# A change to a kernel

A Trainium2 kernel in raw Bass. Each change is traced through the code before it is run; then its result is given, and at the end why.

## The inputs

The reference program's inputs, by name, type and shape:

~~~text
x: float32 [2, 1024, 256]
cond_1024: float32 [2, 256]
L0_cond_w_q: float32 [256, 256]
L0_cond_b_q: float32 [256]
L0_cond_w_k: float32 [256, 256]
L0_cond_b_k: float32 [256]
L0_cond_w_v: float32 [256, 256]
L0_cond_b_v: float32 [256]
L0_cond_w_o: float32 [256, 256]
L0_cond_b_o: float32 [256]
L0_cond_w_f1: float32 [256, 1024]
L0_cond_b_f1: float32 [1024]
L0_cond_w_f2: float32 [1024, 256]
L0_cond_b_f2: float32 [256]
L0_cond_w_ada: float32 [256, 1536]
L0_cond_b_ada: float32 [1536]
~~~

## The kernel

This version passes the check below. Parts that the changes do not touch are left out, as marked.

~~~python
import math
from contextlib import ExitStack
import numpy as np
import concourse.bass as bass
from concourse import mybir
F32 = mybir.dt.float32
F16 = mybir.dt.float16
I32 = mybir.dt.int32
ALU = mybir.AluOpType
ACT = mybir.ActivationFunctionType
AX_X = mybir.AxisListType.X
P = 128
B, S, D, H, FF = 2, 1024, 256, 16, 1024
HD = D // H
KD = D // P
KF = FF // P
TILES = B * S // P
TB = TILES // B
CH = 2
# ... lines 20 to 26 left out
UT = QW // P
LAYER_UNITS = TILES // UT
EPS = 1e-7
EPS2 = EPS * EPS
MAX_TANH = float(np.float32(1.0 - 1e-5))
A = math.atanh(MAX_TANH)
# ... lines 33 to 35 left out
assert C * C > H and A * A / math.sqrt(HD) < 60
SH1, SC1, G1, SH2, SC2, G2 = range(6)
def _atanh_series():
    w = (0.5 - 0.5 * np.cos(np.pi * (np.arange(2000) + 0.5) / 2000)) / 9
    fit = np.polynomial.chebyshev.Chebyshev.fit(w, np.arctanh(np.sqrt(w)) / np.sqrt(w), 4)
    return [float(c) for c in fit.convert(kind=np.polynomial.Polynomial).coef]
ATANH = _atanh_series()
def group(g):
    n = H // HG
# ... lines 45 to 48 left out
ORDER = key_tile_order()
LAST = [ORDER.index((g, KT - 1)) for g in range(GROUPS)]
STAGES = [(g, *part) for part in ((0, 4), (4, 6), (6, KT)) for g in range(2)] + \
    [(g, 0, KT) for g in range(2, GROUPS)]
def timeline():
    fill = {}
# ... lines 55 to 61 stand in the diff
    out += [("uT", 1), ("za", 1), ("zv", 1), ("zb", 1), ("foldF", 0), ("qkT", 0), ("qkT", 1)]
    out += [("split", 1), ("parts", 1), ("foldF", 1), ("foldB", 0)]
    out += [("uT", 2), ("za", 2), ("zv", 2), ("zb", 2), ("qkT", 2), ("qkT", 3)]
    out += [("stage", 0), ("stage", 1), ("sums_zero", 0)]
    put(0, ("split", 2))
    put(4, ("parts", 2))
    put(6, ("uT", 3))
    put(7, ("za", 3))
    put(8, ("zv", 3))
    put(9, ("zb", 3))
    put(10, ("qkT", 4))
    put(11, ("qkT", 5), ("stage", 2), ("stage", 3))
    put(12, ("split", 3))
    put(14, ("parts", 3))
    put(21, ("qkT", 6))
# ... lines 77 to 82 stand in the diff
        put(n + QKT_STEPS[0], ("qkT", 2 * c))
        put(n + QKT_STEPS[1], ("qkT", 2 * c + 1))
    def layers(v, n, d):
        for kind, later in LAYER_STEPS:
            m = {"oT": 2, "y": 2, "u2T": 2, "ff": UT}.get(kind, 1)
            for i in range(m):
                put(n + (later + i * (2 if kind == "ff" else 1)) * d, (kind, m * v + i))
    for v, n in enumerate(LAYERS_AT):
        layers(v, n, LAYERS_PACE)
    layers(LAYER_UNITS - 1, UNITS + 8, 1)
    for n in range(UNITS):
        out.append(("exp", n))
        if n % KTU == KTU - 1 and n >= 2 * KTU - 1:
            out.append(("sums", n // KTU - 1))
        for g in range(GROUPS):
            if n == KTU * LAST[g] + 5:
                out.append(("acc", g))
# ... lines 100 to 109 left out
PROJ_STEPS = (("u", 0), ("u_sq", 2), ("uT", 4), ("za", 6), ("zv", 8), ("zb", 9), ("split", 11), ("parts", 14))
QKT_STEPS = (20, 22)
LAYER_STEPS = (("oT", 0), ("y", 2), ("gy", 4), ("mid", 7), ("mid_tanh", 9), ("x1", 10), ("x1_norm", 14),
               ("x1_rstd", 18), ("u2", 21), ("u2_norm", 24), ("u2T", 24), ("ff", 26), ("end", 33), ("end_y", 36),
               ("end_norm", 39), ("end_tanh", 42))
LAYERS_AT = (74, 138, 202)
LAYERS_PACE = 1.2
TIMELINE = timeline()
SCORES, SUMS = 2, 6
def bank_of(kind, n):
    early = n < 2 if kind == "zb" else n < 4
    return {
        "ada": lambda: SUMS + 1 if n == 0 else SCORES + n - 1, "uT": lambda: 0, "za": lambda: 1, "zv": lambda: 0,
        "zb": lambda: SUMS + 1 if early else 1, "foldT": lambda: SUMS, "foldF": lambda: SUMS,
        "foldB": lambda: SUMS, "qT": lambda: SCORES + 2 * (n % 2) if early else 0,
# ... lines 125 to 130 stand in the diff
        keys = {"qkT": ("kT", "qT")}.get(kind, (kind,))
        if kind in ("ada", "uT", "za", "zv", "zb", "foldT", "foldF", "foldB", "qkT", "accT", "oT", "y", "u2T", "ff"):
            for key in keys:
                bank = bank_of(key, n)
                at[key, n] = (bank, count[bank])
                count[bank] += 1
    return at, count
BANK_USE, BANK_USES = uses_of_banks()
def build(nc, x, cond_t, w_ada, b_ada, w_qkv, b_qkv, w_o, b_o, w_f1, b_f1, b_f1_cols, w_f2, b_f2, out):
    with ExitStack() as ctx:
        def sb(name, shape, dt=F32):
            return ctx.enter_context(nc.sbuf_tensor(name, shape, dt))
        def sem(name):
            return ctx.enter_context(nc.semaphore(name))
        x_sb = sb("x_sb", [P, TILES, D])
        qT = sb("qT", [P, B, H // 2, S], F16)
        kT = sb("kT", [P, B, H // 2, S], F16)
        kz = sb("kz", [P, 2, HG, S], F16)
        v1 = sb("v1", [P, TILES, H, HD + 1])
        probs = sb("probs", [P, RING, HG, QW])
        attn0 = sb("attn0", [P, TB, D])
        accT = sb("accT", [P, QW])
        wo_sb = sb("wo_sb", [P, KD, D])
        fg = sb("fg", [P, KD, 2 * D])
        fg_row = sb("fg_row", [P, 2 * D])
        wqkv_sb = sb("wqkv_sb", [P, KD, 3 * D])
        bqkv_sb = sb("bqkv_sb", [P, 3 * D])
        bo_sb = sb("bo_sb", [P, D])
        b2_sb = sb("b2_sb", [P, D])
        mods = sb("mods", [P, B, 6, D])
        identf = sb("identf", [P, P])
# ... lines 162 to 168 stand in the diff
        sq = proj[:, 2560:4096].rearrange("p (t n) -> p t n", t=CH)
        q_parts = proj[:, 2560:3584].bitcast(F16).rearrange("p (h s e) -> p h s e", s=4, e=HD)
        k_parts = proj[:, 3584:4608].bitcast(F16).rearrange("p (h s e) -> p h s e", s=4, e=HD)
        q_used = qT[:].bitcast(F32)[:, 0, :, 0:D]
        y_sb, x1 = q_used[:, 0:UT], q_used[:, UT:2 * UT]
        u2 = lay[:, 0]
        tT = lay[:, 1].rearrange("p t (k m) -> p t k m", k=KD)
        gz = lay[:, 1]
# ... lines 177 to 181 left out
        u_batch = k_later[:, 0:TB * D].rearrange("p (t d) -> p t d", d=D)
        bada_sb = k_later[:, TB * D:TB * D + 6 * D]
        w1_sb = attn0[:].rearrange("p t d -> p (t d)").rearrange("p (k n) -> p k n", k=KD)
        attn1 = kT[:, 0].rearrange("p h s -> p (h s)").bitcast(F32)[:, 0:TB * D].rearrange("p (t d) -> p t d", d=D)
        attn = [attn0[:], attn1]
        dump = mods[:, 0, SH1:SC1 + 1]
        def u_of(c):
            return u_batch[:, CH * c:CH * (c + 1)] if CH * c < TB else u_two
        at = [0]
        def cols(n):
            at[0] += n
            return small[:, at[0] - n:at[0]]
        stats = cols(2 * TILES).rearrange("p (t s) -> p t s", s=2)
        x_n2, x_rstd, b1_n2 = cols(TILES), cols(TILES), cols(1)
        cols(1)
        cond_sb = cols(KD * B).rearrange("p (k b) -> p k b", k=KD)
        b1c_sb = cols(KF)
        bn = cols(6 * TB).rearrange("p (t s) -> p t s", s=6)
        rowt = [cols(TB) for _ in range(11)]
        usq, ru, clip_t = cols(TB), cols(TB), cols(TB)
        W3 = CH * 3 * (H + 1)
        ss, rn, split_t = cols(W3), cols(W3), cols(W3)
        rden = cols(UT * HG).rearrange("p (t h) -> p t h", h=HG)
# ... lines 205 to 211 stand in the diff
        acc_ps = ctx.enter_context(nc.psum_tensor("acc_ps", [P, 2, QW], F32))
        banks = [wk_ps[:, 0], wk_ps[:, 1], sc_ps[:, 0, 0], sc_ps[:, 0, 1], sc_ps[:, 1, 0], sc_ps[:, 1, 1],
                 acc_ps[:, 0], acc_ps[:, 1]]
        ld_x = [sem(f"ld_x{i}") for i in range(4)]
        ld_cond, ld_bada = sem("ld_cond"), sem("ld_bada")
        ld_ada = [sem(f"ld_ada{i}") for i in range(3)]
        ld_qkv, ld_bqkv, ld_o, ld_bo = sem("ld_qkv"), sem("ld_bqkv"), sem("ld_o"), sem("ld_bo")
        ld_f1, ld_f2, ld_b1, ld_b1c, ld_b2 = sem("ld_f1"), sem("ld_f2"), sem("ld_b1"), sem("ld_b1c"), sem("ld_b2")
        consts = sem("consts")
        bank_full = [sem(f"bank{i}_full") for i in range(8)]
        bank_free = [sem(f"bank{i}_free") for i in range(8)]
        u_ready = sem("u_ready")
        usq_ready = sem("usq_ready")
        zsq_ready = sem("zsq_ready")
        parts_ready = sem("parts_ready")
        kz_ready = [sem(f"kz{i}_ready") for i in range(6)]
        values_ready = sem("values_ready")
        sums_zeroed = sem("sums_zeroed")
        scores_ready = sem("scores_ready")
        probs_ready = sem("probs_ready")
        sums_done = sem("sums_done")
        acc_ready = sem("acc_ready")
        gy_ready = sem("gy_ready")
        ysq_ready = sem("ysq_ready")
        u2_ready, u2sq_ready = sem("u2_ready"), sem("u2sq_ready")
# ... lines 237 to 242 stand in the diff
            bank, use = BANK_USE[key, n]
            eng.wait_ge(bank_full[bank], use + 1)
            return banks[bank], bank_free[bank]
        def drained(eng, key, n):
            bank, use = BANK_USE[key, n]
# ... lines 248 to 253 stand in the diff
            for i in range(2):
                sp.dma_start(x_sb[:, 4 * i:4 * i + 4], x[:, 4 * i:4 * i + 4]).then_inc(ld_x[i], 16)
            for i in range(3):
                sp.dma_start(ada_sb[:, :, 512 * i:512 * (i + 1)], w_ada[:, :, 512 * i:512 * (i + 1)]
                             ).then_inc(ld_ada[i], 16)
# ... lines 259 to 261 left out
            for i in range(2, 4):
                sp.dma_start(x_sb[:, 4 * i:4 * i + 4], x[:, 4 * i:4 * i + 4]).then_inc(ld_x[i], 16)
            sp.dma_start(wo_sb[:], w_o).then_inc(ld_o, 16)
            for kind, n in TIMELINE:
                if kind == "stage":
                    g, t0, t1 = STAGES[n]
                    b, _, hg = group(g)
# ... lines 269 to 272 left out
                    for t in range(t0, t1):
                        drained(sp, "kT", TB * b + t)
                    for odd in range(2):
                        rows = slice(64 * odd, 64 * odd + 64)
                        sp.dma_start(kz[rows, g % 2, odd::2, P * t0:P * t1],
                                     kT[rows, b, 2 * hg:2 * hg + 2, P * t0:P * t1]).then_inc(kz_sem(n), 16)
                elif kind == "end_tanh":
                    sp.wait_ge(out_ready, n + 1)
                    sp.dma_start(out[:, UT * n:UT * (n + 1)], u2).then_inc(stored, 16)
            sp.wait_ge(stored, 16 * LAYER_UNITS)
        @block.gpsimd
        def _(pool):
            n = 0
            for t in (identf, ident):
                pool.memset(t[:], 0.0).then_inc(pool_chain, 1)
                n += 1
                pool.wait_ge(pool_chain, n)
                pool.affine_select(out=t[:], in_=t[:], compare_op=ALU.not_equal, fill=1.0, base=0,
# ... lines 291 to 296 stand in the diff
            act.dma_start(bqkv_sb[:], b_qkv.partition_broadcast(P)).then_inc(ld_bqkv, 16)
            act.dma_start(b1c_sb, b_f1_cols).then_inc(ld_b1c, 16)
            act.dma_start(b1_sb, b_f1.partition_broadcast(P)).then_inc(ld_b1, 16)
            act.dma_start(bo_sb[:], b_o.partition_broadcast(P)).then_inc(ld_bo, 16)
            act.dma_start(b2_sb[:], b_f2.partition_broadcast(P)).then_inc(ld_b2, 16)
            def square(a, junk, total):
                return act.activation(junk, a, ACT.Square, accum_out=total)
            def copy(o, key, n):
# ... lines 305 to 307 left out
                if len(o.shape) == 3:
                    bank = bank.rearrange("p (h m) -> p h m", m=o.shape[2])
                act.activation(o, bank, ACT.Copy).then_inc(freed, 1)
            chain = 0
            tanhs = 0
            for kind, n in TIMELINE:
                if kind == "u_all":
                    for t in range(TB):
                        act.wait_ge(u_ready, t + 1)
                        square(u_batch[:, t], lay[:, t // UT, t % UT], usq[:, t:t + 1]).then_inc(usq_ready, 1)
                elif kind == "u_sq":
                    act.wait_ge(u_ready, CH * (n + 1))
                    for t in range(CH):
                        square(u_two[:, t], sq[:, 0, D * t:D * (t + 1)], usq[:, t:t + 1]).then_inc(usq_ready, 1)
# ... lines 322 to 327 left out
                elif kind == "foldB":
                    copy(fg_row[:], kind, n)
                    act.wait_ge(ld_b1, 16)
                    square(b1_sb, b1_sb, b1_n2).then_inc(b1sq_ready, 1)
                elif kind == "split":
                    for t in range(CH):
                        drained(act, ("zv", "zb")[t], n)
                        act.activation(sq[:, t], z[:, t], ACT.Square).then_inc(zsq_ready, 1)
                elif kind == "qkT" and n < TB:
                    copy(kT[:, 0, :, P * n:P * (n + 1)], "kT", n)
                    copy(qT[:, 0, :, P * n:P * (n + 1)], "qT", n)
                elif kind == "exp":
# ... lines 340 to 343 left out
                    act.activation(probs[:, kt % RING, 2 * (n % 2):2 * (n % 2) + 2], sc_ps[:, n % 2],
                                   ACT.Exp, scale=1.0 / math.sqrt(HD)).then_inc(probs_ready, 1)
                elif kind == "mid":
                    act.wait_ge(gy_ready, 2 * n + 1)
                    if n:
                        act.wait_ge(stored, 16 * n)
                    for i, (a, total) in enumerate(((y_sb, s1), (x1, s2))):
                        for t in range(UT):
                            last = square(a[:, t], (u2, gz)[i][:, t], total[:, t:t + 1])
                    last.then_inc(ysq_ready, 1)
# ... lines 354 to 360 stand in the diff
                    for i, (a, total) in enumerate(((y_sb, s1), (gz, s2))):
                        for t in range(UT):
                            if i:
                                act.wait_ge(act_chain, chain - UT + 1 + t)
                            last = square(a[:, t], u2[:, t], total[:, t:t + 1])
                            if not i:
                                last.then_inc(act_chain, 1)
                                chain += 1
                    last.then_inc(ysq_ready, 1)
                elif kind in ("mid_tanh", "end_tanh"):
                    tanhs += 1
                    act.wait_ge(norm_ready, tanhs)
                    act.activation(tanh_out, tanh_in, ACT.Tanh).then_inc(tanh_ready, 1)
        @block.tensor
        def _(pe):
# ... lines 376 to 391 left out
            for kind, n in TIMELINE:
# ... lines 393 to 419 left out
                elif kind == "uT":
                    bank, filled = take(kind, n)
                    pe.wait_ge(u_ready, CH * (n + 1))
                    if n == 0:
                        pe.wait_ge(consts, 4)
                    turn(bank, [u_of(n)[:, t] for t in range(CH)]).then_inc(filled, 1)
                elif kind == "za":
                    if n == 0:
                        pe.wait_ge(ld_qkv, 16)
                    drained(pe, "uT", n)
# ... lines 430 to 440 left out
                elif kind == "qkT":
                    pe.wait_ge(parts_ready, n // CH + 1)
# ... lines 443 to 464 left out
                elif kind == "sums":
                    g, kt = ORDER[n]
                    b, _, hg = group(g)
# ... lines 468 to 472 left out
                    if g in (0, GROUPS // 2) and kt % CH == 0:
                        pe.wait_ge(values_ready, (TB * b + kt) // CH + 1)
# ... lines 475 to 485 left out
                elif kind == "oT":
                    drained(pe, "accT", (H // HG) * (n // 2 + 1) - 1)
                    bank, filled = take(kind, n)
                    turn(bank, [attn[2 * n // TB][:, (2 * n + t) % TB] for t in range(2)]).then_inc(filled, 1)
                elif kind == "y":
                    if n == 0:
                        pe.wait_ge(ld_o, 16)
                    drained(pe, "oT", n)
# ... lines 494 to 498 left out
                elif kind == "u2T":
                    pe.wait_ge(u2_ready, n // 2 + 1)
                    bank, filled = take(kind, n)
                    turn(bank, [u2[:, 2 * (n % 2) + t] for t in range(2)]).then_inc(filled, 1)
                elif kind == "ff":
                    if n == 0:
                        drained(pe, "foldB", 0)
                    drained(pe, "u2T", n // 2)
                    bank, filled = take(kind, n)
# ... lines 508 to 543 stand in the diff
                link(dve.reciprocal(q, om))
                link(stt(q, n, 1.0, q, ALU.add, ALU.mult))
                link(ts(e2.bitcast(I32), q.bitcast(I32), 0x7F800000, ALU.bitwise_and))
                mark(ts(p1, e2, 1.0, ALU.add))
                mark(ts(m1, e2, -1.0, ALU.mult, 1.0, ALU.add))
                link(ts(q.bitcast(I32), e2.bitcast(I32), 23, ALU.logical_shift_right))
                mark(tt(num, n, p1, ALU.mult))
                mark(tt(den, n, m1, ALU.mult))
                link(ts(q, q.bitcast(I32), 127.0, ALU.subtract, math.log(2.0) / 2, ALU.mult))
                mark(tt(num, num, m1, ALU.add))
                link(tt(den, den, p1, ALU.add))
                link(dve.reciprocal(den, den))
                link(tt(num, num, den, ALU.mult))
                link(tt(den, num, num, ALU.mult))
                link(ts(om, den, ATANH[-1], ALU.mult))
# ... lines 559 to 565 stand in the diff
                link(tt(t1, mean, mean, ALU.mult))
# ... lines 567 to 594 stand in the diff
                    if t < w:
                        first.append(mark(stt(o(t), rows(t), st(t), scale, ALU.subtract, ALU.mult)))
                    if t:
                        after(first[t - 1])
                        row = stt(o(t - 1), o(t - 1), rstd(t - 1), shift, ALU.mult, ALU.add)
                        if each or t == w:
# ... lines 601 to 629 stand in the diff
            dve.wait_ge(ld_bada, 16)
            for part in (SC1, SC2):
                mark(ts(bada_sb[:, D * part:D * (part + 1)], bada_sb[:, D * part:D * (part + 1)], 1.0, ALU.add))
            for i in range(2):
# ... lines 634 to 642 stand in the diff
                       bada_sb[:, 512 * (n % 3):512 * (n % 3 + 1)], ALU.add).then_inc(freed, 1)
                elif kind == "x_stats":
                    for i in range(2 * n, 2 * n + 2):
                        dve.wait_ge(ld_x[i], 16)
# ... lines 647 to 668 stand in the diff
                elif kind in ("za", "zv", "zb"):
                    if n == 0:
                        dve.wait_ge(ld_bqkv, 16)
                    t0 = CH * n if CH * n < TB else 0
                    bank, freed = full(dve, kind, n)
# ... lines 674 to 679 stand in the diff
                        mark(stt(z[:, 0, 2 * D:], bank[:, 0:D], ru[:, t0:t0 + 1], bqkv_sb[:, 2 * D:],
                                 ALU.mult, ALU.add))
                        stt(z[:, 1, 2 * D:], bank[:, D:2 * D], ru[:, t0 + 1:t0 + 2], bqkv_sb[:, 2 * D:],
                            ALU.mult, ALU.add).then_inc(freed, 1)
                    else:
                        stt(z[:, 1, 0:2 * D], bank, ru[:, t0 + 1:t0 + 2], bqkv_sb[:, 0:2 * D],
                            ALU.mult, ALU.add).then_inc(freed, 1)
                elif kind == "split":
                    if n:
                        dve.wait_ge(values_ready, n)
                    nh = CH * 3 * H
                    for t in range(CH):
                        dve.wait_ge(zsq_ready, CH * n + t + 1)
                        link(dve.tensor_reduce(ss[:, 3 * H * t:3 * H * (t + 1)],
# ... lines 694 to 705 stand in the diff
                                  f[:, t, 0:2 * H].unsqueeze(2).to_broadcast([P, 2 * H, HD]), ALU.mult))
                          for t in range(CH)]
                    his = []
                    for t in range(CH):
                        after(qk[t])
                        for s, parts in ((0, q_parts), (1, k_parts)):
                            his.append(mark(dve.tensor_copy(
                                parts[:, H * t:H * (t + 1), 0],
                                z[:, t, D * s:D * (s + 1)].rearrange("p (h e) -> p h e", e=HD))))
                    los = []
                    for t in range(CH):
                        for s, parts, lo in ((0, q_parts, 2), (1, k_parts, 1)):
                            after(his[2 * t + s])
                            los.append(mark(tt(parts[:, H * t:H * (t + 1), lo],
                                               z[:, t, D * s:D * (s + 1)].rearrange("p (h e) -> p h e", e=HD),
                                               parts[:, H * t:H * (t + 1), 0], ALU.subtract)))
                    mark(dve.tensor_copy(q_parts[:, :, 1], q_parts[:, :, 0]))
# ... lines 723 to 733 stand in the diff
                        dve.tensor_copy(dst[:, 1, :, P * (n - TB):P * (n - TB + 1)],
                                        bank.bitcast(F16).rearrange("p (h m) -> p h m", m=P)).then_inc(freed, 1)
                elif kind == "sums_zero":
                    for i in range(SUMS, 8):
                        dve.wait_ge(bank_free[i], BANK_USES[i])
# ... lines 739 to 744 left out
                elif kind == "accT":
# ... lines 746 to 748 left out
                    link(dve.reciprocal(rden, rows[:, :, :, HD]))
                    o = attn[b][:, UT * qh:UT * (qh + 1), HG * HD * hg:HG * HD * (hg + 1)]
                    tt(o.rearrange("p t (h e) -> p t h e", e=HD), rows[:, :, :, 0:HD],
                       rden.unsqueeze(3).to_broadcast([P, UT, HG, HD]), ALU.mult).then_inc(freed, 1)
# ... lines 753 to 756 left out
                elif kind == "y":
                    if n == 0:
                        dve.wait_ge(ld_bo, 16)
                    bank, freed = full(dve, kind, n)
                    mark(stt(y_sb[:, 2 * (n % 2)], bank[:, 0:D], 1.0 / C, bo_sb[:], ALU.mult, ALU.add))
                    stt(y_sb[:, 2 * (n % 2) + 1], bank[:, D:], 1.0 / C, bo_sb[:], ALU.mult, ALU.add).then_inc(freed, 1)
                elif kind == "gy":
                    drained(dve, "y", 2 * n + 1)
# ... lines 765 to 780 stand in the diff
                        xa[t] = mark(stt(x1[:, t], x1[:, t], b_[:, t:t + 1], y_sb[:, t], ALU.mult, ALU.add))
                    after(xa[-1])
# ... lines 783 to 824 stand in the diff
                    for t in range(UT):
                        after(rows[t])
                        rows[t] = mark(stt(y_sb[:, t], y_sb[:, t], r2[:, t:t + 1], gz[:, t], ALU.mult, ALU.add))
# ... lines 828 to 842 stand in the diff
                        after(xa[t])
                        last = stt(u2[:, t], gz[:, t], b_[:, t:t + 1], y_sb[:, t], ALU.mult, ALU.add)
# ... lines 845 to 850 stand in the diff
    import concourse.bacc as bacc
    from concourse.bass_utils import run_bass_kernel_spmd
    def rows(w):
        w = np.asarray(w)
        return np.ascontiguousarray(w.reshape(-1, P, w.shape[-1]).transpose(1, 0, 2))
# ... lines 856 to 858 left out
    arrays = {
        "in_x": rows(np.asarray(x).reshape(B * S, D)),
# ... lines 861 to 877 left out
~~~

## The check

Each version is built for the chip and then run in the instruction-level simulator with its race detector on. The run must end, and the outputs must be finite and agree with the reference within bounds. A version can fail by a data race, a semaphore race, a deadlock, NaN or inf, wrong values, a read of memory that it has not written, or a refusal by the build. The simulator fills memory that was never written with NaN and refuses most reads of bytes that still belong to an earlier tile.

## Change 1, to the kernel above

~~~diff
--- before.py
+++ after.py
@@ -55,7 +55,7 @@
     def put(unit, *jobs):
         for job in jobs:
             fill.setdefault(int(unit), []).append(job)
-    out = [("ada", 0), ("ada_add", 0)] + [("ada", i) for i in range(1, 6)] + [("u_all", 0)]
+    out = [("ada", 0), ("ada_add", 0)] + [("ada", i) for i in range(1, 6)] + [("x_rstd", 0), ("u_all", 0)]
     out += [("uT", 0), ("za", 0), ("zv", 0), ("zb", 0)] + [("ada_add", i) for i in range(1, 6)]
     out += [("split", 0), ("parts", 0)]
     out += [("foldT", i) for i in range(4)]
@@ -77,6 +77,7 @@
     put(22, ("qkT", 7), ("stage", 4), ("stage", 5))
     put(23, ("x_stats", 1))
     put(25, ("x_norm", 1))
+    put(29, ("x_rstd", 1))
     for c, n in zip(range(TB // CH, TILES // CH), PROJ_AT):
         for kind, later in PROJ_STEPS:
             put(n + later, (kind, c))
@@ -125,6 +126,7 @@
         "kT": lambda: SCORES + 1 + 2 * (n % 2) if early else 1, "accT": lambda: n % 2,
         "oT": lambda: n % 2, "y": lambda: n % 2, "u2T": lambda: n % 2, "ff": lambda: n % 2,
     }[kind]()
+TOKEN_STEPS = ("x_rstd", "u_all", "u_sq", "x1_rstd", "mid", "mid_tanh", "u2_norm", "end", "end_norm", "end_tanh")
 def uses_of_banks():
     at, count = {}, [0] * 8
     for kind, n in TIMELINE:
@@ -162,7 +164,7 @@
         ident = sb("ident", [P, P], F16)
         proj = sb("proj", [P, 4608])
         lay = sb("lay", [P, 2, UT, D])
-        small = sb("small", [P, 664])
+        small = sb("small", [P, 696])
         u_two = proj[:, 0:512].rearrange("p (t d) -> p t d", t=CH)
         uT = proj[:, 512:1024].rearrange("p (t k m) -> p t k m", t=CH, k=KD)
         z = proj[:, 1024:2560].rearrange("p (t n) -> p t n", t=CH)
@@ -205,7 +207,7 @@
         s12, rs12, ts12 = cols(2 * UT), cols(2 * UT), cols(2 * UT)
         s1, s2, r_, r_s2 = s12[:, 0:UT], s12[:, UT:], rs12[:, 0:UT], rs12[:, UT:]
         s3, n_, al, y2, p_, a_, b_, t_, n2_1, rstd1, r2, usq2, d1, d2, r1 = (cols(UT) for _ in range(15))
-        tanh_in, tanh_out = cols(UT), cols(UT)
+        tanh_in, tanh_out, clip2_t = cols(UT), cols(UT), cols(UT)
         st1 = cols(2 * UT).rearrange("p (t s) -> p t s", s=2)
         wk_ps = ctx.enter_context(nc.psum_tensor("wk_ps", [P, 2, 512], F32))
         sc_ps = ctx.enter_context(nc.psum_tensor("sc_ps", [P, 2, 2, QW], F32))
@@ -237,6 +239,13 @@
         norm_ready, tanh_ready = sem("norm_ready"), sem("tanh_ready")
         out_ready, stored = sem("out_ready"), sem("stored")
         b1sq_ready = sem("b1sq_ready")
+        logs_ready = sem("logs_ready")
+        rstd_ready = sem("rstd_ready")
+        ru_ready = sem("ru_ready")
+        heads_ready = sem("heads_ready")
+        dots_ready = sem("dots_ready")
+        ab_ready = sem("ab_ready")
+        r2_ready, r1_ready = sem("r2_ready"), sem("r1_ready")
         dve_chain, pool_chain, act_chain = sem("dve_chain"), sem("pool_chain"), sem("act_chain")
         block = ctx.enter_context(nc.Block())
         def full(eng, key, n):
@@ -248,6 +257,79 @@
             eng.wait_ge(bank_free[bank], use + 1)
         def kz_sem(stage):
             return kz_ready[stage if stage < 6 else STAGES[stage][0] % 2]
+        def on_pool(kind, n):
+            return (kind in ("x_rstd", "u_sq") and n > 0
+                    or kind in TOKEN_STEPS and kind not in ("x_rstd", "u_all", "u_sq") and n < LAYER_UNITS - 1)
+        def token_step(work, kind, n):
+            eng, mark, link, ts, mul, add = work.eng, work.mark, work.link, work.ts, work.mul, work.add
+            def mobius_norm():
+                link(ts(s12, s12, EPS2, ALU.max))
+                work.rsqrt(rs12, s12, ts12)
+                mark(ts(r_, r_, A, ALU.mult, 1.0, ALU.min))
+                link(mul(n_, s2, r_s2))
+                mul(tanh_in, n_, r_).then_inc(norm_ready, 1)
+            def mobius_factors(x2, tanhs):
+                mark(ts(b_, x2, -1.0, ALU.mult, 1.0, ALU.add))
+                mark(ts(p_, s3, 2.0, ALU.mult))
+                eng.wait_ge(tanh_ready, tanhs)
+                link(mul(al, tanh_out, r_s2))
+                mark(mul(y2, al, al))
+                mark(mul(p_, p_, al))
+                link(mul(b_, b_, al))
+                mark(mul(y2, y2, s2))
+                link(ts(p_, p_, 1.0, ALU.add))
+                mark(add(a_, p_, y2))
+                link(mul(t_, x2, y2))
+                link(add(t_, t_, p_))
+                ts(t_, t_, EPS, ALU.max).then_inc(ab_ready, 1)
+            if kind in ("x_rstd", "x1_rstd"):
+                eng.wait_ge(logs_ready, n + 1 if kind == "x_rstd" else B + n + 1)
+                st, rstd = ((stats[:, TB * n:TB * (n + 1)], x_rstd[:, TB * n:TB * (n + 1)]) if kind == "x_rstd"
+                            else (st1, rstd1))
+                w = st.shape[1]
+                t2, s = rowt[1][:, 0:w], rowt[3][:, 0:w]
+                t1, t0 = rowt[0][:, 0:w], rowt[2][:, 0:w]
+                link(mul(s, s, t2))
+                link(mul(t1, s, s))
+                link(mul(t1, t1, st[:, :, 1]))
+                link(ts(t1, t1, 1e-6, ALU.add))
+                work.rsqrt(t2, t1, t0)
+                mul(rstd, s, t2).then_inc(rstd_ready, 1)
+            elif kind in ("u_all", "u_sq"):
+                w = TB if kind == "u_all" else CH
+                eng.wait_ge(usq_ready, TB if kind == "u_all" else CH * (n + 1))
+                if kind == "u_sq":
+                    drained(eng, "zb", n - 1)
+                work.clip(ru[:, 0:w], usq[:, 0:w], clip_t[:, 0:w]).then_inc(ru_ready, 1)
+            elif kind == "mid":
+                eng.wait_ge(ysq_ready, 2 * n + 1)
+                mobius_norm()
+            elif kind == "mid_tanh":
+                eng.wait_ge(dots_ready, 3 * n + 1)
+                mobius_factors(x_n2[:, UT * n:UT * (n + 1)], 2 * n + 1)
+            elif kind == "u2_norm":
+                eng.wait_ge(u2sq_ready, n + 1)
+                work.clip(r2, usq2, clip2_t).then_inc(r2_ready, 1)
+            elif kind == "end":
+                eng.wait_ge(r2_ready, n + 1)
+                eng.wait_ge(dots_ready, 3 * n + 2)
+                drained(eng, "ff", UT * n + UT - 1)
+                mark(mul(d2, d2, r2))
+                link(mul(clip2_t, r2, r2))
+                mark(mul(d1, d1, clip2_t))
+                link(ts(d2, d2, 2.0, ALU.mult))
+                link(add(d1, d1, d2))
+                if n == 0:
+                    eng.wait_ge(b1sq_ready, 1)
+                link(ts(d1, d1, b1_n2, ALU.add))
+                link(work.clip(r1, d1, clip2_t))
+                mul(r2, r1, r2).then_inc(r1_ready, 1)
+            elif kind == "end_norm":
+                eng.wait_ge(ysq_ready, 2 * n + 2)
+                mobius_norm()
+            elif kind == "end_tanh":
+                eng.wait_ge(dots_ready, 3 * n + 3)
+                mobius_factors(n2_1, 2 * n + 2)
         @block.sync
         def _(sp):
             sp.dma_start(cond_sb, cond_t).then_inc(ld_cond, 16)
@@ -291,6 +373,20 @@
                                    pattern=[[-1, P]], channel_multiplier=1).then_inc(consts, 1)
             pool.memset(v1[:, :, :, HD:HD + 1], 1.0).then_inc(consts, 1)
             pool.memset(kz[:].bitcast(F32), 0.0).then_inc(consts, 1)
+            work = Work(pool, pool_chain, pool=True)
+            work.count = n
+            for kind, n in TIMELINE:
+                if on_pool(kind, n):
+                    token_step(work, kind, n)
+                elif kind == "parts":
+                    pool.wait_ge(heads_ready, n + 1)
+                    f = ss[:, 0:CH * 3 * H].rearrange("p (t h) -> p t h", t=CH)
+                    values = [work.tt(v1[:, CH * n + t, :, 0:HD],
+                                      z[:, t, 2 * D:3 * D].rearrange("p (h e) -> p h e", e=HD),
+                                      f[:, t, 2 * H:3 * H].unsqueeze(2).to_broadcast([P, H, HD]), ALU.mult)
+                              for t in range(CH)]
+                    work.mark(values[0])
+                    values[1].then_inc(values_ready, 1)
         @block.scalar
         def _(act):
             act.dma_start(bada_sb, b_ada.partition_broadcast(P)).then_inc(ld_bada, 16)
@@ -354,7 +450,7 @@
                 elif kind == "u2_norm":
                     act.wait_ge(u2_ready, n + 1)
                     for t in range(UT):
-                        last = square(u2[:, t], gz[:, t], usq2[:, t:t + 1])
+                        last = square(u2[:, t], y_sb[:, t], usq2[:, t:t + 1])
                     last.then_inc(u2sq_ready, 1)
                 elif kind == "end_norm":
                     act.wait_ge(gy_ready, 2 * n + 2)
@@ -508,36 +604,20 @@
                     product(bank, lambda k: tT[:, n % UT, k], lambda k: fg[:, k]).then_inc(filled, 1)
         @block.vector
         def _(dve):
-            count = [0]
-            def mark(ins):
-                count[0] += 1
-                ins.then_inc(dve_chain, 1)
-                return count[0]
-            def after(n):
-                dve.wait_ge(dve_chain, n)
-            def link(ins):
-                after(mark(ins))
-            def tt(o, a, b, op):
-                return dve.tensor_tensor(o, a, b, op)
-            def ts(o, a, s1, op1, s2=None, op2=None):
-                if op2 is None:
-                    return dve.tensor_scalar(o, a, s1, None, op1)
-                return dve.tensor_scalar(o, a, s1, s2, op1, op2)
-            def stt(o, a, s, b, op1, op2):
-                return dve.scalar_tensor_tensor(o, a, s, b, op1, op2)
-            dumps = [0, 0]
-            def dot(a, b, o):
-                if dumps[-2]:
-                    after(dumps[-2])
-                ins = dve.tensor_tensor_reduce(dump[:, len(dumps) % 2], a, b, 1.0, 0.0, ALU.mult, ALU.add, o)
-                dumps.append(mark(ins))
-                return dumps[-1]
-            def rsqrt(y, a, t):
-                link(ts(y.bitcast(I32), a.bitcast(I32), -0.5, ALU.mult, float(0x5F3759DF), ALU.add))
-                for _ in range(3):
-                    link(tt(t, y, y, ALU.mult))
-                    link(stt(t, t, -0.5, a, ALU.mult, ALU.mult))
-                    link(stt(y, t, 1.5, y, ALU.add, ALU.mult))
+            work = Work(dve, dve_chain)
+            mark, after, link, tt, ts, stt = work.mark, work.after, work.link, work.tt, work.ts, work.stt
+            def dots(a, b, o, uses):
+                if uses > 1:
+                    dve.wait_ge(dots_ready, uses - 1)
+                done = []
+                for t in range(UT):
+                    if t >= 2:
+                        after(done[t - 2])
+                    ins = dve.tensor_tensor_reduce(dump[:, t % 2], a(t), b(t), 1.0, 0.0, ALU.mult, ALU.add,
+                                                   o[:, t:t + 1])
+                    if t < UT - 1:
+                        done.append(mark(ins))
+                ins.then_inc(dots_ready, 1)
             def atanh(o, n, w):
                 om, q, e2, p1, m1, num, den = (t[:, 0:w] for t in rowt[4:11])
                 link(ts(om, n, -1.0, ALU.mult, 1.0, ALU.add))
@@ -559,7 +639,7 @@
                 for c in ATANH[-2:0:-1]:
                     link(stt(om, om, c, den, ALU.add, ALU.mult))
                 link(stt(om, om, ATANH[0], num, ALU.add, ALU.mult))
-                link(tt(o, om, q, ALU.add))
+                return tt(o, om, q, ALU.add)
             def row_norm(st, n2, w):
                 t1, t2, n, s = (t[:, 0:w] for t in rowt[0:4])
                 mean, var = st[:, :, 0], st[:, :, 1]
@@ -567,28 +647,16 @@
                 link(tt(t1, t1, var, ALU.add))
                 mark(ts(n2, t1, float(D), ALU.mult))
                 link(ts(t1, t1, float(D), ALU.mult, EPS2, ALU.max))
-                rsqrt(t2, t1, n)
+                work.rsqrt(t2, t1, n)
                 link(tt(n, t1, t2, ALU.mult))
                 link(ts(n, n, MAX_TANH, ALU.min))
-                atanh(s, n, w)
-            def row_rstd(st, rstd, w):
-                t1, t2, n, s = (t[:, 0:w] for t in rowt[0:4])
-                link(tt(s, s, t2, ALU.mult))
-                link(tt(t1, s, s, ALU.mult))
-                link(tt(t1, t1, st[:, :, 1], ALU.mult))
-                link(ts(t1, t1, 1e-6, ALU.add))
-                rsqrt(t2, t1, n)
-                link(tt(rstd, s, t2, ALU.mult))
+                atanh(s, n, w).then_inc(logs_ready, 1)
             def row_stats(st, rows, w):
                 last = [mark(dve.bn_stats(bn[:, t], rows[:, t])) for t in range(w)]
                 for t in range(w):
                     after(last[t])
                     last[t] = mark(dve.bn_aggr(st[:, t], bn[:, t]))
                 after(last[-1])
-            def clip(r, n2, t):
-                link(ts(n2, n2, EPS2, ALU.max))
-                rsqrt(r, n2, t)
-                link(ts(r, r, A, ALU.mult, 1.0, ALU.min))
             def modulate(o, rows, st, rstd, scale, shift, w, u_sem, each):
                 first = []
                 for t in range(w + 1):
@@ -601,29 +669,8 @@
                             row.then_inc(u_sem, 1)
                         else:
                             mark(row)
-            def mobius_norm():
-                link(ts(s12, s12, EPS2, ALU.max))
-                rsqrt(rs12, s12, ts12)
-                mark(ts(r_, r_, A, ALU.mult, 1.0, ALU.min))
-                link(tt(n_, s2, r_s2, ALU.mult))
-                link(tt(n_, n_, r_, ALU.mult))
-                ts(tanh_in, n_, EPS, ALU.max).then_inc(norm_ready, 1)
-            def mobius_factors(x2, tanhs):
-                dve.wait_ge(norm_ready, tanhs)
-                mark(ts(b_, x2, -1.0, ALU.mult, 1.0, ALU.add))
-                link(dve.reciprocal(n_, tanh_in))
-                link(tt(n_, n_, r_, ALU.mult))
-                dve.wait_ge(tanh_ready, tanhs)
-                link(tt(al, tanh_out, n_, ALU.mult))
-                mark(tt(y2, al, al, ALU.mult))
-                mark(stt(p_, s3, 2.0, al, ALU.mult, ALU.mult))
-                link(tt(b_, b_, al, ALU.mult))
-                mark(tt(y2, y2, s2, ALU.mult))
-                link(ts(p_, p_, 1.0, ALU.add))
-                mark(tt(a_, p_, y2, ALU.add))
-                link(tt(t_, x2, y2, ALU.mult))
-                link(tt(t_, t_, p_, ALU.add))
-                link(ts(t_, t_, EPS, ALU.max))
+            def mobius_ab(uses):
+                dve.wait_ge(ab_ready, uses)
                 link(dve.reciprocal(t_, t_))
                 mark(tt(a_, a_, t_, ALU.mult))
                 link(tt(b_, b_, t_, ALU.mult))
@@ -634,9 +681,9 @@
                 dve.wait_ge(ld_x[i], 16)
             row_stats(stats[:, 0:TB], x_sb[:, 0:TB], TB)
             row_norm(stats[:, 0:TB], x_n2[:, 0:TB], TB)
-            row_rstd(stats[:, 0:TB], x_rstd[:, 0:TB], TB)
-            tanhs = 0
             for kind, n in TIMELINE:
+                if kind in TOKEN_STEPS and not on_pool(kind, n) and kind not in ("u_all", "end_tanh"):
+                    token_step(work, kind, n)
                 if kind == "ada_add":
                     bank, freed = full(dve, "ada", n)
                     tt(mods[:, n // 3, 2 * (n % 3):2 * (n % 3) + 2].rearrange("p m d -> p (m d)"), bank,
@@ -647,22 +694,19 @@
                     row_stats(stats[:, TB * n:TB * (n + 1)], x_sb[:, TB * n:TB * (n + 1)], TB)
                 elif kind == "x_norm":
                     row_norm(stats[:, TB * n:TB * (n + 1)], x_n2[:, TB * n:TB * (n + 1)], TB)
-                    row_rstd(stats[:, TB * n:TB * (n + 1)], x_rstd[:, TB * n:TB * (n + 1)], TB)
                 elif kind in ("u_all", "u"):
                     w, dst = (TB, u_batch) if kind == "u_all" else (CH, u_two)
                     t0 = 0 if kind == "u_all" else CH * n
                     b = t0 // TB
                     if kind == "u_all":
                         drained(dve, "ada", 0)
+                    if n in (0, TB // CH):
+                        dve.wait_ge(rstd_ready, b + 1)
                     modulate(lambda t: dst[:, t], lambda t: x_sb[:, t0 + t], lambda t: stats[:, t0 + t, 0:1],
                              lambda t: x_rstd[:, t0 + t:t0 + t + 1], mods[:, b, SC1], mods[:, b, SH1], w,
                              u_ready, True)
                     if kind == "u_all":
-                        dve.wait_ge(usq_ready, TB)
-                        clip(ru, usq, clip_t)
-                elif kind == "u_sq":
-                    dve.wait_ge(usq_ready, CH * (n + 1))
-                    clip(ru[:, 0:CH], usq[:, 0:CH], clip_t[:, 0:CH])
+                        token_step(work, kind, n)
                 elif kind == "uT" and CH * n >= TB:
                     bank, freed = full(dve, kind, n)
                     dve.tensor_copy(uT.rearrange("p t k m -> p (t k m)"), bank).then_inc(freed, 1)
@@ -674,6 +718,7 @@
                     if kind == "za":
                         if n:
                             dve.wait_ge(values_ready, n)
+                        dve.wait_ge(ru_ready, max(1, n - TB // CH + 2))
                         stt(z[:, 0, 0:2 * D], bank, ru[:, t0:t0 + 1], bqkv_sb[:, 0:2 * D],
                             ALU.mult, ALU.add).then_inc(freed, 1)
                     elif kind == "zv":
@@ -694,12 +739,14 @@
                                                sq[:, t].rearrange("p (h e) -> p h e", e=HD), AX_X, ALU.add))
                     link(dve.tensor_reduce(ss[:, nh:], ss[:, 0:nh].rearrange("p (s h) -> p s h", h=H), AX_X, ALU.add))
                     link(ts(ss, ss, EPS2, ALU.max))
-                    rsqrt(rn, ss, split_t)
+                    work.rsqrt(rn, ss, split_t)
                     link(ts(rn[:, nh:], rn[:, nh:], C * A, ALU.mult, C, ALU.min))
-                    link(stt(ss[:, 0:nh].rearrange("p (s h) -> p s h", h=H),
-                             rn[:, 0:nh].rearrange("p (s h) -> p s h", h=H), A,
-                             rn[:, nh:].unsqueeze(2).to_broadcast([P, CH * 3, H]), ALU.mult, ALU.min))
+                    stt(ss[:, 0:nh].rearrange("p (s h) -> p s h", h=H),
+                        rn[:, 0:nh].rearrange("p (s h) -> p s h", h=H), A,
+                        rn[:, nh:].unsqueeze(2).to_broadcast([P, CH * 3, H]), ALU.mult, ALU.min
+                        ).then_inc(heads_ready, 1)
                 elif kind == "parts":
+                    dve.wait_ge(heads_ready, n + 1)
                     f = ss[:, 0:CH * 3 * H].rearrange("p (t h) -> p t h", t=CH)
                     qk = [mark(tt(z[:, t, 0:2 * D].rearrange("p (h e) -> p h e", e=HD),
                                   z[:, t, 0:2 * D].rearrange("p (h e) -> p h e", e=HD),
@@ -723,11 +770,6 @@
                     after(los[-1])
                     mark(dve.tensor_copy(q_parts[:, :, 3], q_parts[:, :, 2]))
                     dve.tensor_copy(k_parts[:, :, 2:4], k_parts[:, :, 0:2]).then_inc(parts_ready, 1)
-                    values = [tt(v1[:, CH * n + t, :, 0:HD], z[:, t, 2 * D:3 * D].rearrange("p (h e) -> p h e", e=HD),
-                                 f[:, t, 2 * H:3 * H].unsqueeze(2).to_broadcast([P, H, HD]), ALU.mult)
-                              for t in range(CH)]
-                    mark(values[0])
-                    values[1].then_inc(values_ready, 1)
                 elif kind == "qkT" and n >= TB:
                     for key, dst in (("kT", kT), ("qT", qT)):
                         bank, freed = full(dve, key, n)
@@ -765,16 +807,9 @@
                     b = UT * n // TB
                     tt(x1, y_sb, mods[:, b, G1].unsqueeze(1).to_broadcast([P, UT, D]), ALU.mult).then_inc(gy_ready, 1)
                     dve.wait_ge(gy_ready, 2 * n + 1)
-                    for t in range(UT):
-                        last = dot(x1[:, t], x_sb[:, UT * n + t], s3[:, t:t + 1])
-                    after(last)
-                elif kind == "mid":
-                    dve.wait_ge(ysq_ready, 2 * n + 1)
-                    mobius_norm()
-                elif kind == "mid_tanh":
-                    tanhs += 1
-                    mobius_factors(x_n2[:, UT * n:UT * (n + 1)], tanhs)
+                    dots(lambda t: x1[:, t], lambda t: x_sb[:, UT * n + t], s3, 3 * n + 1)
                 elif kind == "x1":
+                    mobius_ab(2 * n + 1)
                     xa = [mark(ts(y_sb[:, t], x_sb[:, UT * n + t], a_[:, t:t + 1], ALU.mult)) for t in range(UT)]
                     for t in range(UT):
                         after(xa[t])
@@ -783,42 +818,31 @@
                     row_stats(st1, x1, UT)
                 elif kind == "x1_norm":
                     row_norm(st1, n2_1, UT)
-                elif kind == "x1_rstd":
-                    row_rstd(st1, rstd1, UT)
                 elif kind == "u2":
                     b = UT * n // TB
                     if n:
                         dve.wait_ge(stored, 16 * n)
+                    dve.wait_ge(rstd_ready, B + n + 1)
                     modulate(lambda t: u2[:, t], lambda t: x1[:, t], lambda t: st1[:, t, 0:1],
                              lambda t: rstd1[:, t:t + 1], mods[:, b, SC2], mods[:, b, SH2], UT,
                              u2_ready, False)
                     dve.wait_ge(u2_ready, n + 1)
-                    for t in range(UT):
-                        dot(u2[:, t], fg_row[:, D:2 * D], d2[:, t:t + 1])
-                elif kind == "u2_norm":
-                    dve.wait_ge(u2sq_ready, n + 1)
-                    clip(r2, usq2, t_)
+                    dots(lambda t: u2[:, t], lambda t: fg_row[:, D:2 * D], d2, 3 * n + 2)
                 elif kind == "ff":
                     bank, freed = full(dve, kind, n)
                     t = n % UT
+                    if not t:
+                        dve.wait_ge(u2sq_ready, n // UT + 1)
                     mark(dve.tensor_copy(y_sb[:, t], bank[:, 0:D]))
-                    after(dumps[-1])
+                    dve.wait_ge(dots_ready, 3 * (n // UT) + 2)
                     dve.tensor_tensor_reduce(dump[:, 0], u2[:, t], bank[:, D:2 * D], 1.0, 0.0, ALU.mult, ALU.add,
                                              d1[:, t:t + 1]).then_inc(freed, 1)
                     drained(dve, kind, n)
-                elif kind == "end":
-                    mark(tt(d2, d2, r2, ALU.mult))
-                    link(tt(t_, r2, r2, ALU.mult))
-                    link(tt(d1, d1, t_, ALU.mult))
-                    link(stt(d1, d2, 2.0, d1, ALU.mult, ALU.add))
-                    if n == 0:
-                        dve.wait_ge(b1sq_ready, 1)
-                        dve.wait_ge(ld_b2, 16)
-                    link(ts(d1, d1, b1_n2, ALU.add))
-                    clip(r1, d1, t_)
-                    link(tt(r2, r1, r2, ALU.mult))
                 elif kind == "end_y":
                     b = UT * n // TB
+                    dve.wait_ge(r1_ready, n + 1)
+                    if n == 0:
+                        dve.wait_ge(ld_b2, 16)
                     rows = []
                     for t in range(UT):
                         rows.append(mark(stt(gz[:, t], fg_row[:, 0:D], r1[:, t:t + 1], b2_sb[:], ALU.mult, ALU.add)))
@@ -828,15 +852,11 @@
                     after(rows[-1])
                     tt(gz, y_sb, mods[:, b, G2].unsqueeze(1).to_broadcast([P, UT, D]), ALU.mult).then_inc(gy_ready, 1)
                     dve.wait_ge(gy_ready, 2 * n + 2)
-                    for t in range(UT):
-                        last = dot(gz[:, t], x1[:, t], s3[:, t:t + 1])
-                    after(last)
-                elif kind == "end_norm":
-                    dve.wait_ge(ysq_ready, 2 * n + 2)
-                    mobius_norm()
+                    dots(lambda t: gz[:, t], lambda t: x1[:, t], s3, 3 * n + 3)
                 elif kind == "end_tanh":
-                    tanhs += 1
-                    mobius_factors(n2_1, tanhs)
+                    if not on_pool(kind, n):
+                        token_step(work, kind, n)
+                    mobius_ab(2 * n + 2)
                     xa = [mark(stt(y_sb[:, t], x1[:, t], a_[:, t:t + 1], x_sb[:, UT * n + t], ALU.mult, ALU.add))
                           for t in range(UT)]
                     for t in range(UT):
@@ -845,6 +865,44 @@
                         if t < UT - 1:
                             mark(last)
                     last.then_inc(out_ready, 1)
+class Work:
+    def __init__(self, eng, chain, pool=False):
+        self.eng, self.chain, self.pool, self.count = eng, chain, pool, 0
+    def mark(self, ins):
+        self.count += 1
+        ins.then_inc(self.chain, 1)
+        return self.count
+    def after(self, n):
+        self.eng.wait_ge(self.chain, n)
+    def link(self, ins):
+        self.after(self.mark(ins))
+    def tt(self, o, a, b, op):
+        return self.eng.tensor_tensor(o, a, b, op)
+    def ts(self, o, a, s1, op1, s2=None, op2=None):
+        if op2 is None:
+            return self.eng.tensor_scalar(o, a, s1, None, op1)
+        return self.eng.tensor_scalar(o, a, s1, s2, op1, op2)
+    def stt(self, o, a, s, b, op1, op2):
+        return self.eng.scalar_tensor_tensor(o, a, s, b, op1, op2)
+    def mul(self, o, a, b):
+        return self.tt(o, a, b, ALU.mult)
+    def add(self, o, a, b):
+        return self.tt(o, a, b, ALU.add)
+    def rsqrt(self, y, a, t):
+        self.link(self.ts(y.bitcast(I32), a.bitcast(I32), -0.5, ALU.mult, float(0x5F3759DF), ALU.add))
+        for _ in range(3):
+            self.link(self.mul(t, y, y))
+            if self.pool:
+                self.link(self.mul(t, t, a))
+                self.link(self.ts(t, t, -0.5, ALU.mult, 1.5, ALU.add))
+                self.link(self.mul(y, y, t))
+            else:
+                self.link(self.stt(t, t, -0.5, a, ALU.mult, ALU.mult))
+                self.link(self.stt(y, t, 1.5, y, ALU.add, ALU.mult))
+    def clip(self, r, n2, t):
+        self.link(self.ts(n2, n2, EPS2, ALU.max))
+        self.rsqrt(r, n2, t)
+        return self.ts(r, r, A, ALU.mult, 1.0, ALU.min)
 def kernel(x, cond_1024, L0_cond_w_q, L0_cond_b_q, L0_cond_w_k, L0_cond_b_k, L0_cond_w_v, L0_cond_b_v,
            L0_cond_w_o, L0_cond_b_o, L0_cond_w_f1, L0_cond_b_f1, L0_cond_w_f2, L0_cond_b_f2,
            L0_cond_w_ada, L0_cond_b_ada):
~~~

### Trace

1. Hunks in the diff's order.
- Timeline: `("x_rstd", 0)` before `("u_all", 0)`, and `put(29, ("x_rstd", 1))`.
- `TOKEN_STEPS` is new. `small` grows from 664 to 696 columns, and `clip2_t` is added.
- Eight semaphores: `logs_ready`, `rstd_ready`, `ru_ready`, `heads_ready`, `dots_ready`, `ab_ready`, `r2_ready`, `r1_ready`.
- `on_pool` and `token_step`: small per-token arithmetic moves to GpSimd, except the first cases and the last layer unit.
- GpSimd block: a timeline loop, with the `v1` products of `parts`.
- ScalarE: the junk output of `u2_norm` moves from `gz` to `y_sb`.
- VectorE: helpers become `Work`; `dots`, `mobius_ab` and new waits replace the moved blocks.
- `Work`: GpSimd's rsqrt avoids `scalar_tensor_tensor`.

2. Sizes. B*S/P gives TILES=16, TB=8, KD=2, CH=2. The PSUM bank views give QW=512, so UT=4 and LAYER_UNITS=4. Columns: 66 through the spare one, 4 and 8 more make 78, `bn` 48 makes 126, `rowt` 88 makes 214, three of 8 make 238, three of W3=102 make 544. With HG=4, `rden` 16 makes 560, 24 makes 584, 60 makes 644, the tanh pair plus `clip2_t` 12 makes 656, `st1` 8 makes 664. This fits 696. HG is inferred from `2*(n%2)` in `exp`.

3. Legality on GpSimd. The Trainium skill (GPSIMD reference) says GpSimd cannot access PSUM. `token_step` touches only `small` columns and semaphores; `parts` touches `v1`, `z` and `ss`, all SBUF. `drained` only waits on a semaphore. The instructions are `tensor_tensor` and `tensor_scalar`, with one per-partition scalar, `b1_n2`. `reciprocal` stays on VectorE in `mobius_ab`. No illegal operand appears.

4. Are GpSimd dependencies waited on? The same page warns that consecutive Pool instructions are not a barrier between cores. `work.count = n` starts at 2, because `n += 1` follows each of the two `pool_chain` increments. In `mobius_factors`: `b_` and `p_` are marked, then `link(mul(al...))` waits for a count that includes both. `y2` and `p_*al` are marked before `link(mul(b_...))`. `y2*s2` is marked before `link(ts(p_...))`, so `a_` and `t_` read finished values. The final `ts(t_)` carries `ab_ready`, and `a_` was covered by the link on `t_`. In `end`, `d2*r2` precedes the linked `clip2_t`, and `d1*clip2_t` precedes the linked doubling. All closed.

5. `x_rstd` and the shared `rowt`. `logs_ready` runs 1 (start), 2 (`x_norm` 1), then 3 to 6. `token_step` asks n+1 for `x_rstd` and B+n+1, that is 3..6, for `x1_rstd`. `rstd_ready` is consumed as 1 by `u_all`, 2 by `u` at n=4, and 3+n by `u2`. Can VectorE rewrite `rowt` while GpSimd uses it? `x_norm(1)` follows the `rstd_ready` 1 wait of `u_all`; `x1_norm(0)` follows wait 2; `x1_norm(n+1)` follows `u2(n)`, wait 3+n. The last read of `om` and `q` precedes `logs_ready`, so the same chain covers it. The same waits guard `st1`.

6. Does `x_rstd(1)` come before the first `u_sq` on GpSimd? `PROJ_AT` is left out, so the unit of `u(4)` is not visible. `x_norm(1)` is at 25 and a `u(4)` entry must follow it. A deadlock would need `PROJ_AT[0]+2` below 29; in an equal unit `x_rstd` is inserted first. This remains an unseen number, not a fault.

7. `ru_ready`: VectorE adds 1 at `u_all`, GpSimd adds for n=4..7. `za` waits max(1, n-2): n=0..3 gives 1, n=4 gives 2, n=7 gives 5. Could GpSimd's increment reach the count before VectorE's? GpSimd first waits `drained(eng, "zb", n - 1)`, zb(3), which is after `za(0)` waited for 1. Thus the increments are ordered and `ru` is not overwritten during its reads. `usq` reuse by ScalarE follows `u(n)`, after `za(n-1)` if the unseen spacing keeps that order.

8. `split` and `parts`. The last `stt` on `ss` increments `heads_ready`; VectorE and GpSimd both wait n+1. VectorE's in-place product covers `z[..., 0:2D]`, GpSimd reads `2D:3D`: disjoint. `za(n+1)` and `split(n+1)` wait `values_ready` n+1 before rewriting `z` and `ss`. `values[0]` is unsignalled except on the chain, but the TensorE page states per-Q7 strict FIFO and an instruction completes only when all eight cores finish, so `values[1]` signals both. The ones column of `v1` is disjoint from `0:HD`.

9. Layer unit n, first trip n=0. `gy` dots gives `dots_ready` 1; `mid` waits `ysq_ready` 1; `mid_tanh` waits `dots_ready` 1 and `tanh_ready` 1; `x1` waits `ab_ready` 1. `u2` dots gives 2, `end` waits 2, `end_y` dots gives 3, `end_tanh` waits 3 and `ab_ready` becomes 2. For n=3 the same formulas give 10, 11, 12 and `ab_ready` 7, 8.
May VectorE's n=3 increments overtake GpSimd's of n=2? VectorE waited `ab_ready` 6, `r1_ready` 3 and `rstd_ready` 5 first, so no.

10. Overwrites across engines. `b_` is written early by GpSimd in `end_tanh(n)`: guarded by `dots_ready` 3n+3, after `x1` used it. `s3` is rewritten only after `mobius_ab`. ScalarE rewrites `s1,s2` after `gy_ready`, which VectorE raises after `mobius_ab`, so GpSimd's reads of `s2` are done. `d1`, `r1`, `r2` are released by `r1_ready` and the next unit's chain. `b1_n2` is waited on at n=0 and reaches VectorE through `r1_ready`. `drained(ff, 4n+3)` covers 4n+2 in the other bank, since VectorE drains each before the next.

11. `dump` reuse: `dots` waits the previous group's count, and t=2,3 wait `done[0]`, `done[1]`. `ff` waits 3(n//4)+2, then drains itself. Closed. The new junk `y_sb`: ScalarE writes it after `u2_ready`, which follows VectorE's reads in `x1`; `ff` with t=0 waits `u2sq_ready` n//4+1 before copying in. This also removes the `gz`/`tT` overlap that the old VectorE wait guarded.

12. Order for deadlock: each GpSimd wait has its producer earlier in the timeline or, on ScalarE, in the same entry: `gy` 4, `mid` 7, `mid_tanh` 9, `x1_norm` 14, `x1_rstd` 18, `u2` 21, `u2_norm` 24, `ff` 26 to 32, `end` 33, `end_y` 36, `end_norm` 39, `end_tanh` 42. The first three units start 64 apart and last about 51. `end_tanh` and `u_all` are excluded from VectorE's head test and called in their branches, so none runs twice.

13. Values. `s12` is clamped to EPS2, so `tanh_in = n_*r_` is about EPS or more even without the removed max. The old factor r_/tanh_in equals 1/n_, which is `r_s2`. GpSimd's rsqrt computes y(1.5-0.5ay²), the same formula. No value fault.

14. Forecast: it passes. The riskiest access is GpSimd's writing of `rowt`, closed by `dve.wait_ge(rstd_ready, B + n + 1)`; the remaining risk is the unseen `PROJ_AT` and GpSimd's handling of the int32 seed.

Verdict before the run: it passes the check (chance of passing: 83 in 100).

### Result

The version passed the check.

## Why change 1 passed

A near version failed with a data race:

~~~text
RaceCondition: Single-core race (core 0)
READ(small) without proper synchronization with prior op WRITE(small) which is Pool instruction #169, but this READ is only synchronized with Pool instructions through #168.
Prior Instruction I-577 :  PL TensorScalarPtr wait:S[pool_chain]>=143 out=[dt.float32@small_set+636:[[696, 128], [1, 4]]] in=[dt.float32@small_set+636:[[696, 128], [1, 4]], 2] op0=AluOpType.mult reverse0=False op1=AluOpType.bypass reverse1=False apply_transpose=False is_tensor_scalar_addr=False is_scalar_tensor_tensor=False is_tensor_tensor_scan=False negate_second_output=False  update:S[pool_chain]++1
[cut]
~~~

From that version to this one:

~~~diff
--- before.py
+++ after.py
@@ -317,6 +317,6 @@
                 mark(mul(d2, d2, r2))
                 link(mul(clip2_t, r2, r2))
-                link(mul(d1, d1, clip2_t))
-                mark(ts(d2, d2, 2.0, ALU.mult))
+                mark(mul(d1, d1, clip2_t))
+                link(ts(d2, d2, 2.0, ALU.mult))
                 link(add(d1, d1, d2))
                 if n == 0:
~~~

The easiest place to break is `end`, now run on GpSimd for n = 0 to 2. There `add(d1, d1, d2)` needs the results of two different instructions. This version writes `mark(mul(d1, d1, clip2_t))`, then `link(ts(d2, d2, 2.0, ALU.mult))`. `link` waits for the chain count of the doubling, and that count also includes the marked multiply. Both inputs are therefore ordered before the add.

The near version had `link(mul(d1, d1, clip2_t))` and then `mark(ts(d2, d2, 2.0, ALU.mult))`, so its wait stopped one instruction short. The message's prior write is a Pool multiply on `small_set+636`, four columns wide. Adding up the `cols` calls puts `d2` at 584 + 13 × 4 = 636, so this is the doubling of `d2`. The reader is cut off; likely it is the `add`, synchronized "only" through #168, likely the `d1` multiply.

The deciding rule comes from the message: a read of what an earlier Pool instruction wrote needs synchronization that reaches that instruction, a wait or an explicit drain. The Trainium skill's GPSIMD page says consecutive Pool instructions are no barrier between cores. Both operands here use the same 128 partitions, so whether the near version would misread on a chip is unclear and was not run.

The trace in hindsight. Step 4 decided it: "`d1*clip2_t` precedes the linked doubling" names the wait on the doubling that the near version lacked; there the multiply also came first, but the doubling was only marked. Step 14 instead ranked the `rowt` writes as riskiest.

Step 13 is false in "`tanh_in = n_*r_` is about EPS or more": the clamp bounds only `n_`, and `r_` is at most 1, so the product can be as small as EPS times `r_`. The outputs still agreed.

Steps 6 and 7 rested on the left-out `PROJ_AT`; the pass settles that doubt for this timeline in the simulator. It also settles there the int32 seed on GpSimd. Step 2 inferred HG; the printed offset 636 fits that layout.

To carry over. When a chain of small operations moves to GpSimd, check for each instruction with two inputs computed on that chain that the last wait before it counts the later of the two writers. Swapping `mark` and `link` on independent neighbours can leave one input unordered.
